# A change to a kernel

A Trainium2 kernel in raw Bass. Each change is traced through the code before it is run; then its result is given, and at the end why.

## The inputs

The reference program's inputs, by name, type and shape:

~~~text
x: float32 [32, 64, 512]
ctx_4096: float32 [32, 64, 512]
g_xattn: float32 [1]
g_ffn: float32 [1]
L0_xattn_Wq: float32 [4096, 512]
L0_xattn_Wk: float32 [1024, 512]
L0_xattn_Wv: float32 [1024, 512]
L0_xattn_Wd: float32 [512, 4096]
L0_ffn_qweight: int32 [512, 384]
L0_ffn_weight_scale: float32 [512, 1]
L0_ffn_weight_zero_point: float32 [512, 1]
L0_ffn_bias: float32 [512]
~~~

## The kernel

This version passes the check below. Parts that the changes do not touch are left out, as marked.

~~~python
from contextlib import ExitStack
import concourse.bass as bass
from concourse import mybir
F32 = mybir.dt.float32
F16 = mybir.dt.float16
I32 = mybir.dt.int32
ALU = mybir.AluOpType
ACT = mybir.ActivationFunctionType
AX = mybir.AxisListType
P = 128
B, S, D = 32, 64, 512
HEADS, GROUPS, DK = 32, 8, 128
HPG = HEADS // GROUPS
KC = D // P
TOKENS = B * S
BT = 512
BLOCKS = TOKENS // BT
TILES = BT // P
BPB = BT // S
PAIRS = HPG // 2
HI, LO = 0, 1
PASSES = ((HI, HI), (HI, LO), (LO, HI))
UNITS = 10
LN_EPS = 1e-5
XN_SCALE = 2.0 ** 8
W_SCALE = 2.0 ** 12
Q_SCALE = 2.0 ** -15
K_SCALE = 2.0 ** -20
P_SCALE = 2.0 ** 10
AV_SCALE = 2.0 ** -10
SCORE_UNSCALE = 1.0 / (XN_SCALE * W_SCALE * Q_SCALE * W_SCALE * W_SCALE * K_SCALE) * DK ** -0.5
Y_UNSCALE = 1.0 / (W_SCALE * W_SCALE * K_SCALE * W_SCALE)
MASKED = -3.0e38
EXPONENT = 0x7F800000
RSQRT_MAGIC = 0x5F3759DF
def build(nc, x, ctxT, wqT, wkT, wvT, wdT, g_x, g_f, qw, w_scale, w_zero, bias, out):
    with ExitStack() as stack:
        def sb(name, shape, dt=F32):
            return stack.enter_context(nc.sbuf_tensor(name, shape, dt))
        def bank(name):
            return stack.enter_context(nc.psum_tensor(name, [P, BT], F32))
        def sem(name):
            return stack.enter_context(nc.semaphore(name))
# ... lines 44 to 67 left out
        ZERO_ROW, SCALE_ROW, BIAS_ROW = range(3)
# ... lines 69 to 98 left out
        rs = sb("rs", [P, 5, TILES])
        rs_t = sb("rs_t", [P, 2, TILES])
        rstd = sb("rstd", [P, TILES])
        x_sum = sb("x_sum", [P, TILES])
        pa = [bank("pa0"), bank("pa1")]
        py = [bank("py0"), bank("py1")]
        av = [bank("av0"), bank("av1")]
# ... lines 106 to 110 left out
        wqkv_ld = sem("wqkv_ld")
# ... lines 112 to 121 left out
        w_red_ok = sem("w_red_ok")
# ... lines 123 to 131 left out
        wv_hi, wv_lo = sem("wv_hi"), sem("wv_lo")
# ... lines 133 to 140 left out
        x_hi, x_lo = sem("x_hi"), sem("x_lo")
        xT_mm = sem("xT_mm")
        xT_ok = sem("xT_ok")
        q_mm, q_hi, q_lo = sem("q_mm"), sem("q_hi"), sem("q_lo")
        k_mm, k_hi, k_lo = sem("k_mm"), sem("k_hi"), sem("k_lo")
        v_mm, v_hi, v_lo = sem("v_mm"), sem("v_hi"), sem("v_lo")
# ... lines 147 to 161 left out
        f_zero, f_scaled, xb_ok, f_out = sem("f_zero"), sem("f_scaled"), sem("xb_ok"), sem("f_out")
        def wait(eng, s, count):
            if not isinstance(count, int) or count > 0:
                eng.wait_ge(s, count)
        def groups(eng, step):
            for tb in range(BLOCKS):
                step(0, tb, True, False)
            with eng.Fori(1, GROUPS - 1) as g:
                for tb in range(BLOCKS):
                    step(g, tb, False, False)
            for tb in range(BLOCKS):
                step(GROUPS - 1, tb, False, True)
        def following(g, tb):
            return (g, tb + 1, 4 * g + tb + 1) if tb + 1 < BLOCKS else (g + 1, 0, 4 * g + BLOCKS)
        def toks(tb):
            return slice(tb * BT, (tb + 1) * BT)
        block = stack.enter_context(nc.Block())
        @block.sync
        def _(sp):
            def load_x(tb):
                sp.dma_start(xacc[:, tb * TILES:(tb + 1) * TILES, :],
                             x[tb * TILES:(tb + 1) * TILES].rearrange("t p d -> p t d")).then_inc(x_ld[tb], 16)
            def load_ctx(tb):
                wait(sp, c_hi, tb - 1)
                wait(sp, c_lo, tb - 1)
                sp.dma_start(c_raw[:, tb % 2, :], ctxT[tb]).then_inc(c_ld[tb], 16)
            def load_qkv(g):
                sp.dma_start(raw_k[:, :, :], wkT[g].rearrange("p (k n) -> p k n", k=KC)).then_inc(wqkv_ld, 16)
                sp.dma_start(raw_q[:, :, :, :], wqT[g].rearrange("p (h k n) -> p h k n", h=HPG, k=KC)).then_inc(wqkv_ld, 16)
                sp.dma_start(raw_v[:, :, :], wvT[g].rearrange("p (k n) -> p k n", k=KC)).then_inc(wqkv_ld, 16)
            def load_d(g):
                sp.dma_start(raw_d[:, :, :], wdT[g].rearrange("p (h n) -> p h n", h=HPG)).then_inc(wd_ld, 16)
            def duplicate_v(m, par):
                sp.wait_ge(v_hi, m + 1)
# ... lines 196 to 198 left out
                        sp.dma_start(v_dup[half * S:(half + 1) * S, par, src::2, :, :],
                                     v_nat[src * S:(src + 1) * S, :, :, :]).then_inc(v_dup_ld[par], 16)
            load_x(0)
            load_ctx(0)
            load_qkv(0)
            sp.dma_start(gates[:, 0:1], g_x.partition_broadcast(P)).then_inc(g_ld, 16)
            sp.dma_start(gates[:, 1:2], g_f.partition_broadcast(P)).then_inc(g_ld, 16)
            load_d(0)
            load_x(1)
            load_ctx(1)
            load_x(2)
# ... lines 210 to 212 left out
            def step(g, tb, first, last):
# ... lines 214 to 216 left out
                if not last and tb == 0:
# ... lines 218 to 220 left out
                    sp.wait_ge(wk_lo, g + 1)
                    sp.wait_ge(wv_hi, g + 1)
                    sp.wait_ge(wv_lo, g + 1)
                    load_qkv(g + 1)
                    sp.wait_ge(wd_hi, 4 * (g + 1))
# ... lines 226 to 231 left out
                    sp.dma_start(ff_rows[:, ZERO_ROW, :], w_zero.partition_broadcast(P)).then_inc(ff_ld, 16)
                    sp.dma_start(ff_rows[:, SCALE_ROW, :], w_scale.partition_broadcast(P)).then_inc(ff_ld, 16)
                    sp.dma_start(ff_rows[:, BIAS_ROW, :], bias.partition_broadcast(P)).then_inc(ff_ld, 16)
                if last and tb > 0:
                    store(tb - 1)
                if not (last and tb == BLOCKS - 1):
                    duplicate_v(m, tbm % 2)
            def store(tb):
                for t in range(tb * TILES, (tb + 1) * TILES):
                    sp.wait_ge(f_out, t + 1)
                    sp.dma_start(out[t], xacc[:, t, :]).then_inc(stored, 16)
            groups(sp, step)
            store(BLOCKS - 1)
            sp.wait_ge(stored, 16 * BLOCKS * TILES)
        @block.gpsimd
        def _(pool):
            pool.memset(ident[:, :], 0.0).then_inc(const_0, 1)
            pool.memset(mask[:, :, :], 0.0).then_inc(const_0, 1)
            pool.wait_ge(const_0, 2)
            pool.affine_select(out=ident[:, :], in_=ident[:, :], compare_op=ALU.not_equal, fill=1.0, base=0,
                               pattern=[[-1, P]], channel_multiplier=1).then_inc(const_ok, 1)
            for half in range(2):
                pool.wait_ge(const_ok, half + 1)
                rows = mask[half * S:(half + 1) * S, 0, :]
                pool.affine_select(out=rows, in_=rows, compare_op=ALU.is_ge, fill=MASKED, base=0,
                                   pattern=[[-1, S]], channel_multiplier=1).then_inc(const_ok, 1)
            def reduce_ctx(tb):
                pool.wait_ge(c_max_ok, tb + 1)
                pool.partition_all_reduce(c_all[:, tb:tb + 1], c_max[:, tb:tb + 1], P,
                                          bass.bass_isa.ReduceOp.max).then_inc(c_red_ok, 1)
            def reduce_w(g):
                pool.wait_ge(w_max_ok, 4 * (g + 1))
                pool.sem_inc(w_max_seen, 1)
                pool.partition_all_reduce(w_all[:, :], w_max[:, :], P,
                                          bass.bass_isa.ReduceOp.max).then_inc(w_red_ok, 1)
            pool.wait_ge(const_ok, 3)
            reduce_ctx(0)
            pool.wait_ge(c_red_ok, 1)
            reduce_w(0)
            pool.wait_ge(w_red_ok, 1)
            reduce_ctx(1)
            def step(g, tb, first, last):
                if first and tb < 2:
                    reduce_ctx(tb + 2)
                if not last and tb == 1:
                    reduce_w(g + 1)
                if last and tb > 0:
                    residual(tb - 1)
            def residual(tb):
                for t in range(tb * TILES, (tb + 1) * TILES):
                    if t == 0:
                        pool.wait_ge(row_ok, 3)
                    pool.wait_ge(xn_ok, BLOCKS * TILES + t + 1)
                    pool.tensor_tensor(xacc[:, t, :], xacc[:, t, :], ff_rows[:, BIAS_ROW, :],
                                       ALU.add).then_inc(xb_ok, 1)
# ... lines 287 to 289 left out
        def _(act):
            def split_ctx(tb):
                act.wait_ge(c_ld[tb], 16)
                act.wait_ge(c_mul_ok, tb + 1)
                act.activation(cT[:, HI, :, toks(tb)], c_raw[:, tb % 2, :].rearrange("p (k n) -> p k n", k=KC),
                               ACT.Copy, scale=c_mul[:, tb:tb + 1]).then_inc(c_hi, 1)
            def split_wq(g, h):
                if h == 0:
                    act.wait_ge(w_mul_ok, g + 1)
                act.activation(wq[:, HI, h, :, :], raw_q[:, h, :, :], ACT.Copy,
                               scale=w_mul[:, 0:1]).then_inc(wq_hi, 1)
            def split_wk(g):
                act.wait_ge(w_mul_ok, g + 1)
                act.activation(wk[:, HI, :, :], raw_k[:, :, :], ACT.Copy, scale=w_mul[:, 1:2]).then_inc(wk_hi, 1)
            def split_wv(g):
                act.activation(wv[:, HI, :, :], raw_v[:, :, :], ACT.Copy, scale=w_mul[:, 2:3]).then_inc(wv_hi, 1)
            def split_wd(g):
                wait(act, y_mm, 16 * g)
                for h in range(HPG):
                    act.activation(wd[:, HI, h, :], raw_d[:, h, :], ACT.Copy, scale=w_mul[:, 3:4]).then_inc(wd_hi, 1)
            def q_part(m, h):
                act.wait_ge(q_mm, 4 * m + h + 1)
                act.activation(q[:, HI, :, h, :], pa[h % 2][:, :].rearrange("p (b s) -> p b s", b=BPB), ACT.Copy,
                               scale=Q_SCALE).then_inc(q_hi, 1)
            def k_part(m):
                act.wait_ge(k_mm, m + 1)
                act.activation(k[:, HI, :], pa[0][:, :], ACT.Copy, scale=K_SCALE).then_inc(k_hi, 1)
            def v_part(m, par):
                act.wait_ge(v_mm, m + 1)
                wait(act, v_dup_ld[1 - par], 32 * (m + par))
                act.activation(v_nat[:, :, HI, :], pa[1][:, :].rearrange("p (t n) -> p t n", t=TILES), ACT.Copy,
                               scale=K_SCALE).then_inc(v_hi, 1)
            def ln_hi(t, summed):
                act.wait_ge(xn_ok, t + 1)
                wait(act, xT_mm, t - 1)
                act.activation(xh[:, t % 2, HI, :], xn[:, t % 2, :], ACT.Copy,
                               accum_out=x_sum[:, t % TILES:t % TILES + 1] if summed else None).then_inc(x_hi, 1)
            def ln_out(t):
                act.wait_ge(xT_mm, t + 1)
                at = t % (BLOCKS * TILES) * P
                act.copy(xT[:, :, :, at:at + P],
                         av[t % 2][:, :].bitcast(F16).rearrange("p (c k n) -> p c k n", c=2, k=KC)).then_inc(xT_ok, 1)
            def exp(n, p):
                act.wait_ge(shifted, 2 * n + p + 1)
                act.activation(sc[:, p, :, :], sc[:, p, :, :], ACT.Exp).then_inc(exp_ok, 1)
            def p_part(n, p):
                act.wait_ge(norm_ok, 2 * n + p + 1)
                act.copy(pr[:, p, :, HI, :], sc[:, p, :, :]).then_inc(p_hi, 1)
            def p_transposed(n, p):
                act.wait_ge(pT_mm, 2 * n + p + 1)
                act.copy(pT[:, :, 2 * p:2 * p + 2, :],
                         pp[:, :].bitcast(F16).rearrange("p (b e s) -> p b e s", b=BPB, e=2)).then_inc(pT_ok, 1)
            def av_part(n, j):
                act.wait_ge(av_mm, 4 * n + j + 1)
                for bb in range(2):
                    at = (2 * j + bb) * S
                    last = act.activation(att[:, HI, :, at:at + S],
                                          av[j % 2][:, bb * 256:(bb + 1) * 256].rearrange("p (h s) -> p h s", h=HPG),
                                          ACT.Copy, scale=AV_SCALE)
                last.then_inc(av_hi, 1)
            def block_tiles(tb, base, summed):
                t0 = base + tb * TILES
                ln_hi(t0, summed)
                for t in range(t0 + 1, t0 + TILES):
                    ln_hi(t, summed)
                    ln_out(t - 1)
                ln_out(t0 + TILES - 1)
            act.wait_ge(g_ld, 32)
            act.activation(tg[:, :], gates[:, :], ACT.Tanh).then_inc(tanh_ok, 1)
            block_tiles(0, 0, False)
            for h in range(HPG):
                split_wq(0, h)
            split_wk(0)
            split_wv(0)
            split_ctx(0)
            for h in range(HPG):
                q_part(0, h)
            k_part(0)
            v_part(0, 0)
            split_ctx(1)
            block_tiles(1, 0, False)
            def step(g, tb, first, last):
                n = 4 * g + tb
                gm, tbm, m = following(g, tb)
                ahead = not (last and tb == BLOCKS - 1)
                if tb == 0:
                    if not first:
                        act.wait_ge(wd_ld, 16 * (g + 1))
                    split_wd(g)
                if ahead:
                    q_part(m, 0)
                    if tb == 2 and not last:
                        split_wq(g + 1, 0)
                exp(n, 0)
                if ahead:
                    q_part(m, 1)
                    if tb == 2 and not last:
                        split_wq(g + 1, 1)
                p_part(n, 0)
                exp(n, 1)
                if ahead:
                    q_part(m, 2)
                    if tb == 2 and not last:
                        split_wq(g + 1, 2)
                if last and tb > 0:
                    block_tiles(tb - 1, BLOCKS * TILES, True)
                p_part(n, 1)
                p_transposed(n, 0)
                if ahead:
                    q_part(m, 3)
                    if tb == 2 and not last:
                        split_wq(g + 1, 3)
                p_transposed(n, 1)
                if ahead:
                    k_part(m)
                    if tb == 2 and not last:
                        split_wk(g + 1)
                av_part(n, 0)
                av_part(n, 1)
                if ahead:
                    v_part(m, tbm % 2)
                    if tb == 2 and not last:
                        split_wv(g + 1)
                av_part(n, 2)
                av_part(n, 3)
                if first and tb < 2:
                    split_ctx(tb + 2)
                    block_tiles(tb + 2, 0, False)
            groups(act, step)
            block_tiles(BLOCKS - 1, BLOCKS * TILES, True)
        @block.vector
        def _(dve):
            def power_of_two(raw, guarded, pow2, inverse, factor, cols, red_ok, grd_ok, pow_ok, inv_ok_, mul_ok, count):
                dve.wait_ge(red_ok, count)
                dve.tensor_scalar(guarded[:, cols], raw[:, cols], 1e-30, None, ALU.max).then_inc(grd_ok, 1)
                dve.wait_ge(grd_ok, count)
                dve.tensor_scalar(pow2[:, cols].bitcast(I32), guarded[:, cols].bitcast(I32), EXPONENT, None,
# ... lines 427 to 429 left out
                dve.wait_ge(inv_ok_, count)
                dve.tensor_scalar(factor[:, cols], inverse[:, cols], W_SCALE, None, ALU.mult).then_inc(mul_ok, 1)
            def ctx_max(tb):
                dve.wait_ge(c_ld[tb], 16)
                dve.tensor_reduce(c_max[:, tb:tb + 1], c_raw[:, tb % 2, :], AX.X, ALU.max,
                                  apply_absolute_value=True).then_inc(c_max_ok, 1)
            def ctx_lo(tb):
                power_of_two(c_all, c_grd, c_pow, c_inv, c_mul, slice(tb, tb + 1),
                             c_red_ok, c_grd_ok, c_pow_ok, c_inv_ok, c_mul_ok, tb + 1)
# ... lines 439 to 443 left out
                                                    scalar=c_mul[:, tb:tb + 1], in1=cT[:, HI, kc, toks(tb)],
                                                    op0=ALU.mult, op1=ALU.subtract)
                last.then_inc(c_lo, 1)
            def weight_max(g):
                dve.wait_ge(wqkv_ld, 48 * (g + 1))
                for i, raw in enumerate((raw_q[:, :, :, :].rearrange("p h k n -> p (h k n)"),
                                         raw_k[:, :, :].rearrange("p k n -> p (k n)"),
                                         raw_v[:, :, :].rearrange("p k n -> p (k n)"),
                                         raw_d[:, :, :].rearrange("p h n -> p (h n)"))):
                    if i == 3:
                        dve.wait_ge(wd_ld, 16 * (g + 1))
                    dve.tensor_reduce(w_max[:, i:i + 1], raw, AX.X, ALU.max,
                                      apply_absolute_value=True).then_inc(w_max_ok, 1)
            def weight_scale(g):
                power_of_two(w_all, w_grd, w_pow, w_inv, w_mul, slice(0, 4),
                             w_red_ok, w_grd_ok, w_pow_ok, w_inv_ok, w_mul_ok, g + 1)
                for i in range(2):
                    dve.tensor_tensor(w_prod[:, i:i + 1], w_pow[:, 2 * i:2 * i + 1], w_pow[:, 2 * i + 1:2 * i + 2],
                                      ALU.mult).then_inc(w_prod_ok, 1)
                dve.wait_ge(w_mul_ok, g + 1)
# ... lines 464 to 477 left out
            def split_wq(g, h):
                dve.wait_ge(wq_hi, 4 * g + h + 1)
                lo_part(wq[:, LO, h, :, :], raw_q[:, h, :, :], w_mul[:, 0:1], wq[:, HI, h, :, :], wq_lo)
            def split_wk(g):
                dve.wait_ge(wk_hi, g + 1)
                lo_part(wk[:, LO, :, :], raw_k[:, :, :], w_mul[:, 1:2], wk[:, HI, :, :], wk_lo)
            def split_wv(g):
                dve.wait_ge(wv_hi, g + 1)
                lo_part(wv[:, LO, :, :], raw_v[:, :, :], w_mul[:, 2:3], wv[:, HI, :, :], wv_lo)
            def split_wd(g):
                for h in range(HPG):
                    dve.wait_ge(wd_hi, 4 * g + h + 1)
                    lo_part(wd[:, LO, h, :], raw_d[:, h, :], w_mul[:, 3:4], wd[:, HI, h, :], wd_lo)
            def q_part(m, h):
                dve.wait_ge(q_hi, 4 * m + h + 1)
                lo_part(q[:, LO, :, h, :], pa[h % 2][:, :].rearrange("p (b s) -> p b s", b=BPB), Q_SCALE,
                        q[:, HI, :, h, :], q_lo)
            def k_part(m):
                dve.wait_ge(k_hi, m + 1)
                lo_part(k[:, LO, :], pa[0][:, :], K_SCALE, k[:, HI, :], k_lo)
            def v_part(m):
                dve.wait_ge(v_hi, m + 1)
                lo_part(v_nat[:, :, LO, :], pa[1][:, :].rearrange("p (t n) -> p t n", t=TILES), K_SCALE,
                        v_nat[:, :, HI, :], v_lo)
# ... lines 502 to 512 left out
            def normalise(n, p):
                dve.wait_ge(exp_ok, 2 * n + p + 1)
                dve.tensor_reduce(row_sum[:, p, :], sc[:, p, :, :], AX.X, ALU.add).then_inc(sum_ok, 1)
                dve.wait_ge(sum_ok, 2 * n + p + 1)
                dve.reciprocal(row_inv[:, p, :], row_sum[:, p, :]).then_inc(inv_ok, 1)
                dve.wait_ge(inv_ok, 2 * n + p + 1)
                dve.scalar_tensor_tensor(out=sc[:, p, :, :], in0=sc[:, p, :, :], scalar=P_SCALE,
                                         in1=row_inv[:, p, :].unsqueeze(2).to_broadcast([P, BPB, S]),
                                         op0=ALU.mult, op1=ALU.mult).then_inc(norm_ok, 1)
            def p_part(n, p):
                dve.wait_ge(p_hi, 2 * n + p + 1)
                dve.tensor_tensor(pr[:, p, :, LO, :], sc[:, p, :, :], pr[:, p, :, HI, :],
                                  ALU.subtract).then_inc(p_lo, 1)
            def av_part(n, j):
                dve.wait_ge(av_hi, 4 * n + j + 1)
                for bb in range(2):
                    at = (2 * j + bb) * S
                    last = dve.scalar_tensor_tensor(
                        out=att[:, LO, :, at:at + S],
                        in0=av[j % 2][:, bb * 256:(bb + 1) * 256].rearrange("p (h s) -> p h s", h=HPG),
                        scalar=AV_SCALE, in1=att[:, HI, :, at:at + S], op0=ALU.mult, op1=ALU.subtract)
                last.then_inc(av_lo, 1)
            def y_part(n, tb, j):
                dve.wait_ge(y_mm, 4 * n + j + 1)
                t = tb * TILES + j
                dve.scalar_tensor_tensor(out=xacc[:, t, :], in0=py[j % 2][:, :], scalar=f_y[:, tb:tb + 1],
                                         in1=xacc[:, t, :], op0=ALU.mult, op1=ALU.add).then_inc(y_ok, 1)
# ... lines 540 to 592 left out
            def ffn_out(t):
                dve.wait_ge(f_mm, t + 1)
                dve.scalar_tensor_tensor(out=xs[:, t % 2, :], in0=ff_rows[:, ZERO_ROW, :],
                                         scalar=x_sum[:, t % TILES:t % TILES + 1],
                                         in1=py[t % 2][:, :], op0=ALU.mult, op1=ALU.add).then_inc(f_zero, 1)
                dve.wait_ge(f_zero, t + 1)
                dve.tensor_tensor(xs[:, t % 2, :], xs[:, t % 2, :], ff_rows[:, SCALE_ROW, :],
                                  ALU.mult).then_inc(f_scaled, 1)
                dve.wait_ge(f_scaled, t + 1)
                dve.wait_ge(xb_ok, t + 1)
                dve.tensor_tensor(xacc[:, t, :], xacc[:, t, :], xs[:, t % 2, :], ALU.add).then_inc(f_out, 1)
            ln_stats(0, False)
            for t in range(TILES):
                ln_tile(t)
            ctx_max(0)
            weight_max(0)
            weight_scale(0)
            for h in range(HPG):
                split_wq(0, h)
# ... lines 612 to 614 left out
            dve.wait_ge(tanh_ok, 1)
            dve.tensor_scalar(tgy[:, :], tg[:, 0:1], Y_UNSCALE, None, ALU.mult).then_inc(tgy_ok, 1)
            dve.wait_ge(tgy_ok, 1)
            ctx_max(1)
            for h in range(HPG):
                q_part(0, h)
            k_part(0)
            v_part(0)
            ctx_lo(1)
            ln_stats(1, False)
            for t in range(TILES, 2 * TILES):
                ln_tile(t)
            def step(g, tb, first, last):
                n = 4 * g + tb
                gm, tbm, m = following(g, tb)
                ahead = not (last and tb == BLOCKS - 1)
                reweigh = tb == 2 and not last
                if first:
                    if tb == 0:
                        dve.wait_ge(const_ok, 3)
                    unscale(g, slice(tb, tb + 1), 2 * (tb + 1))
                elif tb == 0:
                    unscale(g, slice(0, BLOCKS), 2 * BLOCKS + 2 * g)
                scores(n, tb, 0)
                if ahead:
                    q_part(m, 0)
                    if reweigh:
                        split_wq(g + 1, 0)
                scores(n, tb, 1)
                normalise(n, 0)
                if ahead:
                    q_part(m, 1)
                    if reweigh:
                        split_wq(g + 1, 1)
                p_part(n, 0)
                if last and tb > 0:
                    ln_stats(tb - 1, True)
                    for t in range(2):
                        ln_tile((BLOCKS + tb - 1) * TILES + t)
                normalise(n, 1)
                if ahead:
                    q_part(m, 2)
                    if reweigh:
                        split_wq(g + 1, 2)
                if last and tb > 0:
                    for t in range(2, TILES):
                        ln_tile((BLOCKS + tb - 1) * TILES + t)
                p_part(n, 1)
                if ahead:
                    q_part(m, 3)
                    if reweigh:
                        split_wq(g + 1, 3)
                    k_part(m)
                    if reweigh:
                        split_wk(g + 1)
                if tb == 0:
                    split_wd(g)
                if tb == 1 and not last:
                    weight_max(g + 1)
                if first and tb < 2:
                    ctx_max(tb + 2)
                av_part(n, 0)
                av_part(n, 1)
                if ahead:
                    v_part(m)
                    if reweigh:
                        split_wv(g + 1)
                if tb == 1 and not last:
                    weight_scale(g + 1)
                if last and tb == 0:
                    ffn_weights()
                av_part(n, 2)
                av_part(n, 3)
                if first and tb < 2:
                    ctx_lo(tb + 2)
                    ln_stats(tb + 2, False)
                if last and tb > 0:
                    for t in range(TILES):
                        ffn_out((tb - 1) * TILES + t)
                for j in range(TILES):
                    if first and tb < 2:
                        ln_tile((tb + 2) * TILES + j)
                    y_part(n, tb, j)
            groups(dve, step)
            ln_stats(BLOCKS - 1, True)
            for t in range(TILES):
                ln_tile((2 * BLOCKS - 1) * TILES + t)
            for t in range(TILES):
                ffn_out((BLOCKS - 1) * TILES + t)
        @block.tensor
        def _(pe):
            def product(out, stationary, moving, count):
                for i in range(count):
                    for a, b in PASSES:
                        last = pe.matmul(out, stationary(a, i), moving(b, i),
                                         start=(i == 0 and (a, b) == PASSES[0]),
                                         stop=(i == count - 1 and (a, b) == PASSES[-1]))
                return last
            def q_unit(gm, tbm, m, h, in_first):
                pe.wait_ge(wq_hi, 4 * gm + h + 1)
                pe.wait_ge(wq_lo, 4 * gm + h + 1)
                if h == 0:
                    if in_first:
                        pe.wait_ge(xT_ok, TILES * (tbm + 1))
                    wait(pe, k_hi, m)
                    wait(pe, k_lo, m)
# ... lines 721 to 723 left out
                else:
                    pe.wait_ge(q_hi, 4 * m + h - 1)
                    pe.wait_ge(q_lo, 4 * m + h - 1)
                product(pa[h % 2][:, :], lambda a, i: wq[:, a, h, i, :], lambda b, i: xT[:, b, i, toks(tbm)],
                        KC).then_inc(q_mm, 1)
            def k_unit(gm, tbm, m, in_first):
                pe.wait_ge(wk_hi, gm + 1)
                pe.wait_ge(wk_lo, gm + 1)
                if in_first:
                    pe.wait_ge(c_hi, tbm + 1)
                    pe.wait_ge(c_lo, tbm + 1)
                pe.wait_ge(q_hi, 4 * m + 3)
                pe.wait_ge(q_lo, 4 * m + 3)
                product(pa[0][:, :], lambda a, i: wk[:, a, i, :], lambda b, i: cT[:, b, i, toks(tbm)],
                        KC).then_inc(k_mm, 1)
            def v_unit(gm, tbm, m):
                pe.wait_ge(wv_hi, gm + 1)
                pe.wait_ge(wv_lo, gm + 1)
                pe.wait_ge(q_hi, 4 * m + 4)
                pe.wait_ge(q_lo, 4 * m + 4)
                for t in range(TILES):
                    at = tbm * BT + t * P
                    last = product(pa[1][:, t * P:(t + 1) * P], lambda a, i: cT[:, a, i, at:at + P],
                                   lambda b, i: wv[:, b, i, :], KC)
                last.then_inc(v_mm, 1)
            def score_unit(n, p):
                pe.wait_ge(q_hi, 4 * n + 2 * p + 2)
                pe.wait_ge(q_lo, 4 * n + 2 * p + 2)
                if p == 0:
                    pe.wait_ge(k_hi, n + 1)
                    pe.wait_ge(k_lo, n + 1)
                wait(pe, s_masked, 2 * n + p)
                for b in range(BPB):
                    for a, c in PASSES:
# ... lines 758 to 809 left out
            def ffn_unit(t, y_before):
                if t == 0:
                    pe.wait_ge(ffw_ok, 4)
                pe.wait_ge(xT_ok, BLOCKS * TILES + t + 1)
                if t % TILES < 2:
                    pe.wait_ge(y_ok, y_before)
                else:
                    pe.wait_ge(f_zero, t - 1)
                for i in range(KC):
                    for a in (HI, LO):
                        last = pe.matmul(py[t % 2][:, :], xT[:, a, i, t * P:(t + 1) * P], ff_w[:, i, :],
# ... lines 821 to 824 left out
                ln_transpose(t, 0)
            for h in range(HPG):
                q_unit(0, 0, 0, h, True)
            k_unit(0, 0, 0, True)
            v_unit(0, 0, 0)
            for t in range(TILES, 2 * TILES):
                ln_transpose(t, 0)
            def step(g, tb, first, last):
                n = 4 * g + tb
                gm, tbm, m = following(g, tb)
                ahead = not (last and tb == BLOCKS - 1)
                in_first = first and tbm > 0
                score_unit(n, 0)
                if ahead:
                    q_unit(gm, tbm, m, 0, in_first)
                score_unit(n, 1)
                if ahead:
                    q_unit(gm, tbm, m, 1, in_first)
                    q_unit(gm, tbm, m, 2, in_first)
                if last and tb > 0:
                    for t in range(TILES):
                        ln_transpose((BLOCKS + tb - 1) * TILES + t, 4 * n)
                p_transpose(n, 0)
                if ahead:
                    q_unit(gm, tbm, m, 3, in_first)
                p_transpose(n, 1)
                if ahead:
                    k_unit(gm, tbm, m, in_first)
                if first and tb > 0 and tb < 3:
                    pe.wait_ge(xT_ok, (tb + 2) * TILES)
                elif first and tb == 0:
                    pe.wait_ge(xT_ok, 2 * TILES)
                elif last and tb > 0:
                    pe.wait_ge(xT_ok, (BLOCKS + tb) * TILES)
                av_unit(n, tb % 2, 0)
                av_unit(n, tb % 2, 1)
                if ahead:
                    v_unit(gm, tbm, m)
                av_unit(n, tb % 2, 2)
                av_unit(n, tb % 2, 3)
                if last and tb > 0:
                    for t in range(TILES):
                        ffn_unit((tb - 1) * TILES + t, 4 * n)
                    pe.wait_ge(f_zero, tb * TILES)
                y_unit(g, n, 0)
                y_unit(g, n, 1)
                if first and tb < 2:
                    ln_transpose((tb + 2) * TILES, 4 * n + 4)
                y_unit(g, n, 2)
                if first and tb < 2:
                    ln_transpose((tb + 2) * TILES + 1, 4 * n + 4)
                y_unit(g, n, 3)
                if first and tb < 2:
                    ln_transpose((tb + 2) * TILES + 2, 4 * n + 4)
                    ln_transpose((tb + 2) * TILES + 3, 4 * n + 4)
            groups(pe, step)
            for t in range(TILES):
                ln_transpose((2 * BLOCKS - 1) * TILES + t, 4 * BLOCKS * GROUPS)
            for t in range((BLOCKS - 1) * TILES, BLOCKS * TILES):
                ffn_unit(t, 4 * BLOCKS * GROUPS)
def kernel(**inputs):
    import numpy as np
    import concourse.bacc as bacc
# ... lines 888 to 905 left out
    args = [nc.dram_tensor(f"in_{name}", v.shape, mybir.dt.from_np(v.dtype), kind="ExternalInput").ap()
            for name, v in laid.items()]
    result = nc.dram_tensor("out_x", (BLOCKS * TILES, P, D), F32, kind="ExternalOutput").ap()
# ... lines 909 to 912 left out
~~~

## The check

Each version is built for the chip and then run in the instruction-level simulator with its race detector on. The run must end, and the outputs must be finite and agree with the reference within bounds. A version can fail by a data race, a semaphore race, a deadlock, NaN or inf, wrong values, a read of memory that it has not written, or a refusal by the build. The simulator fills memory that was never written with NaN and refuses most reads of bytes that still belong to an earlier tile. The race detector takes semaphore waits and drains, with what follows from them, as order. Queue order serves between TensorE's matmuls and transposes, except in the row-tile case below; on another engine it does not order a compute instruction's write after an earlier compute instruction's read, whatever the distance. It also counts as data races, when nothing orders them, two engines on one PSUM bank and 32-partition quadrant, reads included; two matmuls from different row tiles of one tiling mode into one bank and quadrant; and two Pool instructions in which different Q7 cores both read or both write the same 16 partitions, the cores being counted from each operand's start partition. A wait on an engine's compute instruction covers its earlier compute instructions. Most reads of SBUF or PSUM bytes last written under another tensor's name are refused, padding included.

## Change 1, to the kernel above

~~~diff
--- before.py
+++ after.py
@@ -99,7 +99,7 @@
         rs = sb("rs", [P, 5, TILES])
         rs_t = sb("rs_t", [P, 2, TILES])
         rstd = sb("rstd", [P, TILES])
-        x_sum = sb("x_sum", [P, TILES])
+        x_sum = sb("x_sum", [P, BLOCKS * TILES])
         pa = [bank("pa0"), bank("pa1")]
         py = [bank("py0"), bank("py1")]
         av = [bank("av0"), bank("av1")]
@@ -199,11 +199,11 @@
                         sp.dma_start(v_dup[half * S:(half + 1) * S, par, src::2, :, :],
                                      v_nat[src * S:(src + 1) * S, :, :, :]).then_inc(v_dup_ld[par], 16)
             load_x(0)
-            load_ctx(0)
             load_qkv(0)
+            load_d(0)
             sp.dma_start(gates[:, 0:1], g_x.partition_broadcast(P)).then_inc(g_ld, 16)
             sp.dma_start(gates[:, 1:2], g_f.partition_broadcast(P)).then_inc(g_ld, 16)
-            load_d(0)
+            load_ctx(0)
             load_x(1)
             load_ctx(1)
             load_x(2)
@@ -232,8 +232,8 @@
                     sp.dma_start(ff_rows[:, ZERO_ROW, :], w_zero.partition_broadcast(P)).then_inc(ff_ld, 16)
                     sp.dma_start(ff_rows[:, SCALE_ROW, :], w_scale.partition_broadcast(P)).then_inc(ff_ld, 16)
                     sp.dma_start(ff_rows[:, BIAS_ROW, :], bias.partition_broadcast(P)).then_inc(ff_ld, 16)
-                if last and tb > 0:
-                    store(tb - 1)
+                if last and tb > 1:
+                    store(tb - 2)
                 if not (last and tb == BLOCKS - 1):
                     duplicate_v(m, tbm % 2)
             def store(tb):
@@ -241,6 +241,7 @@
                     sp.wait_ge(f_out, t + 1)
                     sp.dma_start(out[t], xacc[:, t, :]).then_inc(stored, 16)
             groups(sp, step)
+            store(BLOCKS - 2)
             store(BLOCKS - 1)
             sp.wait_ge(stored, 16 * BLOCKS * TILES)
         @block.gpsimd
@@ -265,15 +266,15 @@
                 pool.partition_all_reduce(w_all[:, :], w_max[:, :], P,
                                           bass.bass_isa.ReduceOp.max).then_inc(w_red_ok, 1)
             pool.wait_ge(const_ok, 3)
+            reduce_w(0)
+            pool.wait_ge(w_red_ok, 1)
             reduce_ctx(0)
             pool.wait_ge(c_red_ok, 1)
-            reduce_w(0)
-            pool.wait_ge(w_red_ok, 1)
             reduce_ctx(1)
             def step(g, tb, first, last):
-                if first and tb < 2:
-                    reduce_ctx(tb + 2)
-                if not last and tb == 1:
+                if first and tb in (1, 2):
+                    reduce_ctx(tb + 1)
+                if not last and tb == (2 if first else 1):
                     reduce_w(g + 1)
                 if last and tb > 0:
                     residual(tb - 1)
@@ -323,7 +324,7 @@
                 act.wait_ge(xn_ok, t + 1)
                 wait(act, xT_mm, t - 1)
                 act.activation(xh[:, t % 2, HI, :], xn[:, t % 2, :], ACT.Copy,
-                               accum_out=x_sum[:, t % TILES:t % TILES + 1] if summed else None).then_inc(x_hi, 1)
+                               accum_out=x_sum[:, t - BLOCKS * TILES:t - BLOCKS * TILES + 1] if summed else None).then_inc(x_hi, 1)
             def ln_out(t):
                 act.wait_ge(xT_mm, t + 1)
                 at = t % (BLOCKS * TILES) * P
@@ -354,67 +355,78 @@
                     ln_hi(t, summed)
                     ln_out(t - 1)
                 ln_out(t0 + TILES - 1)
+            def next_weights(g, part):
+                if part == 0:
+                    for h in range(HPG):
+                        split_wq(g, h)
+                else:
+                    split_wk(g)
+                    split_wv(g)
+            block_tiles(0, 0, False)
             act.wait_ge(g_ld, 32)
             act.activation(tg[:, :], gates[:, :], ACT.Tanh).then_inc(tanh_ok, 1)
-            block_tiles(0, 0, False)
-            for h in range(HPG):
-                split_wq(0, h)
-            split_wk(0)
-            split_wv(0)
+            next_weights(0, 0)
+            next_weights(0, 1)
             split_ctx(0)
-            for h in range(HPG):
-                q_part(0, h)
+            q_part(0, 0)
+            q_part(0, 1)
+            ln_hi(TILES, False)
+            q_part(0, 2)
+            ln_hi(TILES + 1, False)
+            ln_out(TILES)
+            q_part(0, 3)
+            ln_hi(TILES + 2, False)
+            ln_out(TILES + 1)
             k_part(0)
+            ln_hi(TILES + 3, False)
+            ln_out(TILES + 2)
             v_part(0, 0)
-            split_ctx(1)
-            block_tiles(1, 0, False)
+            ln_out(TILES + 3)
             def step(g, tb, first, last):
                 n = 4 * g + tb
                 gm, tbm, m = following(g, tb)
                 ahead = not (last and tb == BLOCKS - 1)
+                reweigh = tb == 2 and not last
+                ln = (tb + 2) * TILES if first and tb < 2 else (BLOCKS + tb - 1) * TILES if last and tb > 0 else None
+                if ahead:
+                    q_part(m, 0)
+                exp(n, 0)
                 if tb == 0:
                     if not first:
                         act.wait_ge(wd_ld, 16 * (g + 1))
                     split_wd(g)
                 if ahead:
-                    q_part(m, 0)
-                    if tb == 2 and not last:
-                        split_wq(g + 1, 0)
-                exp(n, 0)
-                if ahead:
                     q_part(m, 1)
-                    if tb == 2 and not last:
-                        split_wq(g + 1, 1)
                 p_part(n, 0)
                 exp(n, 1)
+                if first and tb < 3:
+                    split_ctx(tb + 1)
                 if ahead:
                     q_part(m, 2)
-                    if tb == 2 and not last:
-                        split_wq(g + 1, 2)
-                if last and tb > 0:
-                    block_tiles(tb - 1, BLOCKS * TILES, True)
                 p_part(n, 1)
+                if ahead:
+                    q_part(m, 3)
                 p_transposed(n, 0)
                 if ahead:
-                    q_part(m, 3)
-                    if tb == 2 and not last:
-                        split_wq(g + 1, 3)
+                    k_part(m)
                 p_transposed(n, 1)
-                if ahead:
-                    k_part(m)
-                    if tb == 2 and not last:
-                        split_wk(g + 1)
                 av_part(n, 0)
                 av_part(n, 1)
                 if ahead:
                     v_part(m, tbm % 2)
-                    if tb == 2 and not last:
-                        split_wv(g + 1)
                 av_part(n, 2)
+                if reweigh:
+                    next_weights(g + 1, 0)
+                if ln is not None:
+                    ln_hi(ln, last)
                 av_part(n, 3)
-                if first and tb < 2:
-                    split_ctx(tb + 2)
-                    block_tiles(tb + 2, 0, False)
+                if reweigh:
+                    next_weights(g + 1, 1)
+                if ln is not None:
+                    for t in range(ln + 1, ln + TILES):
+                        ln_hi(t, last)
+                        ln_out(t - 1)
+                    ln_out(ln + TILES - 1)
             groups(act, step)
             block_tiles(BLOCKS - 1, BLOCKS * TILES, True)
         @block.vector
@@ -444,12 +456,15 @@
                                                     scalar=c_mul[:, tb:tb + 1], in1=cT[:, HI, kc, toks(tb)],
                                                     op0=ALU.mult, op1=ALU.subtract)
                 last.then_inc(c_lo, 1)
-            def weight_max(g):
-                dve.wait_ge(wqkv_ld, 48 * (g + 1))
+            def weight_max(g, which):
+                if 0 in which:
+                    dve.wait_ge(wqkv_ld, 48 * (g + 1))
                 for i, raw in enumerate((raw_q[:, :, :, :].rearrange("p h k n -> p (h k n)"),
                                          raw_k[:, :, :].rearrange("p k n -> p (k n)"),
                                          raw_v[:, :, :].rearrange("p k n -> p (k n)"),
                                          raw_d[:, :, :].rearrange("p h n -> p (h n)"))):
+                    if i not in which:
+                        continue
                     if i == 3:
                         dve.wait_ge(wd_ld, 16 * (g + 1))
                     dve.tensor_reduce(w_max[:, i:i + 1], raw, AX.X, ALU.max,
@@ -593,7 +608,7 @@
             def ffn_out(t):
                 dve.wait_ge(f_mm, t + 1)
                 dve.scalar_tensor_tensor(out=xs[:, t % 2, :], in0=ff_rows[:, ZERO_ROW, :],
-                                         scalar=x_sum[:, t % TILES:t % TILES + 1],
+                                         scalar=x_sum[:, t:t + 1],
                                          in1=py[t % 2][:, :], op0=ALU.mult, op1=ALU.add).then_inc(f_zero, 1)
                 dve.wait_ge(f_zero, t + 1)
                 dve.tensor_tensor(xs[:, t % 2, :], xs[:, t % 2, :], ff_rows[:, SCALE_ROW, :],
@@ -604,8 +619,8 @@
             ln_stats(0, False)
             for t in range(TILES):
                 ln_tile(t)
+            weight_max(0, range(4))
             ctx_max(0)
-            weight_max(0)
             weight_scale(0)
             for h in range(HPG):
                 split_wq(0, h)
@@ -615,20 +630,21 @@
             dve.wait_ge(tanh_ok, 1)
             dve.tensor_scalar(tgy[:, :], tg[:, 0:1], Y_UNSCALE, None, ALU.mult).then_inc(tgy_ok, 1)
             dve.wait_ge(tgy_ok, 1)
+            q_part(0, 0)
+            ln_stats(1, False)
+            for h in range(1, HPG):
+                q_part(0, h)
+                ln_tile(TILES + h - 1)
+            k_part(0)
+            ln_tile(2 * TILES - 1)
+            v_part(0)
             ctx_max(1)
-            for h in range(HPG):
-                q_part(0, h)
-            k_part(0)
-            v_part(0)
-            ctx_lo(1)
-            ln_stats(1, False)
-            for t in range(TILES, 2 * TILES):
-                ln_tile(t)
             def step(g, tb, first, last):
                 n = 4 * g + tb
                 gm, tbm, m = following(g, tb)
                 ahead = not (last and tb == BLOCKS - 1)
                 reweigh = tb == 2 and not last
+                ln = (tb + 2) * TILES if first and tb < 2 else (BLOCKS + tb - 1) * TILES if last and tb > 0 else None
                 if first:
                     if tb == 0:
                         dve.wait_ge(const_ok, 3)
@@ -638,69 +654,63 @@
                 scores(n, tb, 0)
                 if ahead:
                     q_part(m, 0)
-                    if reweigh:
-                        split_wq(g + 1, 0)
                 scores(n, tb, 1)
                 normalise(n, 0)
                 if ahead:
                     q_part(m, 1)
-                    if reweigh:
-                        split_wq(g + 1, 1)
                 p_part(n, 0)
-                if last and tb > 0:
-                    ln_stats(tb - 1, True)
-                    for t in range(2):
-                        ln_tile((BLOCKS + tb - 1) * TILES + t)
+                if first and tb in (1, 2):
+                    ctx_max(tb + 1)
                 normalise(n, 1)
                 if ahead:
                     q_part(m, 2)
-                    if reweigh:
-                        split_wq(g + 1, 2)
-                if last and tb > 0:
-                    for t in range(2, TILES):
-                        ln_tile((BLOCKS + tb - 1) * TILES + t)
                 p_part(n, 1)
+                if first and tb < 3:
+                    ctx_lo(tb + 1)
+                if reweigh and not first:
+                    weight_scale(g + 1)
+                if last and tb > 1:
+                    for t in range(TILES):
+                        ffn_out((tb - 2) * TILES + t)
                 if ahead:
                     q_part(m, 3)
-                    if reweigh:
-                        split_wq(g + 1, 3)
-                    k_part(m)
-                    if reweigh:
-                        split_wk(g + 1)
                 if tb == 0:
                     split_wd(g)
-                if tb == 1 and not last:
-                    weight_max(g + 1)
-                if first and tb < 2:
-                    ctx_max(tb + 2)
+                if ahead:
+                    k_part(m)
+                if reweigh and first:
+                    weight_max(g + 1, range(4))
+                if ln is not None:
+                    ln_stats(ln // TILES % BLOCKS, last)
                 av_part(n, 0)
                 av_part(n, 1)
                 if ahead:
                     v_part(m)
+                if reweigh and first:
+                    weight_scale(g + 1)
+                for j in range(TILES):
+                    if ln is not None:
+                        ln_tile(ln + j)
+                    y_part(n, tb, j)
+                    if j < 2:
+                        av_part(n, j + 2)
+                    if tb == 1 and not first and not last:
+                        weight_max(g + 1, ((0,), (1, 2), (3,), ())[j])
                     if reweigh:
-                        split_wv(g + 1)
-                if tb == 1 and not last:
-                    weight_scale(g + 1)
+                        if j < 2:
+                            split_wq(g + 1, 2 * j)
+                            split_wq(g + 1, 2 * j + 1)
+                        elif j == 2:
+                            split_wk(g + 1)
+                            split_wv(g + 1)
                 if last and tb == 0:
                     ffn_weights()
-                av_part(n, 2)
-                av_part(n, 3)
-                if first and tb < 2:
-                    ctx_lo(tb + 2)
-                    ln_stats(tb + 2, False)
-                if last and tb > 0:
-                    for t in range(TILES):
-                        ffn_out((tb - 1) * TILES + t)
-                for j in range(TILES):
-                    if first and tb < 2:
-                        ln_tile((tb + 2) * TILES + j)
-                    y_part(n, tb, j)
             groups(dve, step)
             ln_stats(BLOCKS - 1, True)
             for t in range(TILES):
                 ln_tile((2 * BLOCKS - 1) * TILES + t)
-            for t in range(TILES):
-                ffn_out((BLOCKS - 1) * TILES + t)
+            for t in range((BLOCKS - 2) * TILES, BLOCKS * TILES):
+                ffn_out(t)
         @block.tensor
         def _(pe):
             def product(out, stationary, moving, count):
@@ -736,16 +746,18 @@
                 pe.wait_ge(q_lo, 4 * m + 3)
                 product(pa[0][:, :], lambda a, i: wk[:, a, i, :], lambda b, i: cT[:, b, i, toks(tbm)],
                         KC).then_inc(k_mm, 1)
-            def v_unit(gm, tbm, m):
-                pe.wait_ge(wv_hi, gm + 1)
-                pe.wait_ge(wv_lo, gm + 1)
-                pe.wait_ge(q_hi, 4 * m + 4)
-                pe.wait_ge(q_lo, 4 * m + 4)
-                for t in range(TILES):
+            def v_unit(gm, tbm, m, tiles):
+                if 0 in tiles:
+                    pe.wait_ge(wv_hi, gm + 1)
+                    pe.wait_ge(wv_lo, gm + 1)
+                    pe.wait_ge(q_hi, 4 * m + 4)
+                    pe.wait_ge(q_lo, 4 * m + 4)
+                for t in tiles:
                     at = tbm * BT + t * P
                     last = product(pa[1][:, t * P:(t + 1) * P], lambda a, i: cT[:, a, i, at:at + P],
                                    lambda b, i: wv[:, b, i, :], KC)
-                last.then_inc(v_mm, 1)
+                if TILES - 1 in tiles:
+                    last.then_inc(v_mm, 1)
             def score_unit(n, p):
                 pe.wait_ge(q_hi, 4 * n + 2 * p + 2)
                 pe.wait_ge(q_lo, 4 * n + 2 * p + 2)
@@ -813,8 +825,7 @@
                 pe.wait_ge(xT_ok, BLOCKS * TILES + t + 1)
                 if t % TILES < 2:
                     pe.wait_ge(y_ok, y_before)
-                else:
-                    pe.wait_ge(f_zero, t - 1)
+                wait(pe, f_zero, t - 1)
                 for i in range(KC):
                     for a in (HI, LO):
                         last = pe.matmul(py[t % 2][:, :], xT[:, a, i, t * P:(t + 1) * P], ff_w[:, i, :],
@@ -825,15 +836,19 @@
                 ln_transpose(t, 0)
             for h in range(HPG):
                 q_unit(0, 0, 0, h, True)
+                if h >= 2:
+                    ln_transpose(TILES + h - 2, 0)
             k_unit(0, 0, 0, True)
-            v_unit(0, 0, 0)
-            for t in range(TILES, 2 * TILES):
-                ln_transpose(t, 0)
+            ln_transpose(TILES + 2, 0)
+            v_unit(0, 0, 0, range(TILES))
+            ln_transpose(TILES + 3, 0)
             def step(g, tb, first, last):
                 n = 4 * g + tb
                 gm, tbm, m = following(g, tb)
                 ahead = not (last and tb == BLOCKS - 1)
                 in_first = first and tbm > 0
+                ln = (tb + 2) * TILES if first and tb < 2 else (BLOCKS + tb - 1) * TILES if last and tb > 0 else None
+                ffn = last and tb > 1
                 score_unit(n, 0)
                 if ahead:
                     q_unit(gm, tbm, m, 0, in_first)
@@ -841,47 +856,48 @@
                 if ahead:
                     q_unit(gm, tbm, m, 1, in_first)
                     q_unit(gm, tbm, m, 2, in_first)
-                if last and tb > 0:
+                if ffn:
                     for t in range(TILES):
-                        ln_transpose((BLOCKS + tb - 1) * TILES + t, 4 * n)
+                        ffn_unit((tb - 2) * TILES + t, 4 * n)
+                if ahead:
+                    q_unit(gm, tbm, m, 3, in_first)
                 p_transpose(n, 0)
                 if ahead:
-                    q_unit(gm, tbm, m, 3, in_first)
+                    k_unit(gm, tbm, m, in_first)
                 p_transpose(n, 1)
                 if ahead:
-                    k_unit(gm, tbm, m, in_first)
-                if first and tb > 0 and tb < 3:
-                    pe.wait_ge(xT_ok, (tb + 2) * TILES)
-                elif first and tb == 0:
-                    pe.wait_ge(xT_ok, 2 * TILES)
-                elif last and tb > 0:
-                    pe.wait_ge(xT_ok, (BLOCKS + tb) * TILES)
+                    v_unit(gm, tbm, m, range(TILES // 2))
+                if first and tb < 3:
+                    pe.wait_ge(xT_ok, (tb + 2) * TILES if tb < 2 else BLOCKS * TILES)
+                elif last and tb > 1:
+                    pe.wait_ge(xT_ok, (BLOCKS + tb - 1) * TILES)
                 av_unit(n, tb % 2, 0)
                 av_unit(n, tb % 2, 1)
                 if ahead:
-                    v_unit(gm, tbm, m)
+                    v_unit(gm, tbm, m, range(TILES // 2, TILES))
+                if ffn:
+                    pe.wait_ge(f_zero, (tb - 1) * TILES)
+                y_unit(g, n, 0)
                 av_unit(n, tb % 2, 2)
+                y_unit(g, n, 1)
                 av_unit(n, tb % 2, 3)
-                if last and tb > 0:
-                    for t in range(TILES):
-                        ffn_unit((tb - 1) * TILES + t, 4 * n)
-                    pe.wait_ge(f_zero, tb * TILES)
-                y_unit(g, n, 0)
-                y_unit(g, n, 1)
-                if first and tb < 2:
-                    ln_transpose((tb + 2) * TILES, 4 * n + 4)
+                if ln is not None:
+                    ln_transpose(ln, 4 * n + 4)
                 y_unit(g, n, 2)
-                if first and tb < 2:
-                    ln_transpose((tb + 2) * TILES + 1, 4 * n + 4)
+                if ln is not None:
+                    ln_transpose(ln + 1, 4 * n + 4)
                 y_unit(g, n, 3)
-                if first and tb < 2:
-                    ln_transpose((tb + 2) * TILES + 2, 4 * n + 4)
-                    ln_transpose((tb + 2) * TILES + 3, 4 * n + 4)
+                if ln is not None:
+                    ln_transpose(ln + 2, 4 * n + 4)
+                    ln_transpose(ln + 3, 4 * n + 4)
             groups(pe, step)
-            for t in range(TILES):
-                ln_transpose((2 * BLOCKS - 1) * TILES + t, 4 * BLOCKS * GROUPS)
+            for t in range((BLOCKS - 2) * TILES, (BLOCKS - 1) * TILES):
+                ffn_unit(t, 4 * BLOCKS * GROUPS)
             for t in range((BLOCKS - 1) * TILES, BLOCKS * TILES):
-                ffn_unit(t, 4 * BLOCKS * GROUPS)
+                ln_transpose(BLOCKS * TILES + t, 4 * BLOCKS * GROUPS)
+                if t > (BLOCKS - 1) * TILES:
+                    ffn_unit(t - 1, 4 * BLOCKS * GROUPS)
+            ffn_unit(BLOCKS * TILES - 1, 4 * BLOCKS * GROUPS)
 def kernel(**inputs):
     import numpy as np
     import concourse.bacc as bacc
~~~

### Trace

1. Hunks in order.
 - `x_sum` grows to 16 columns.
 - SP: `load_d(0)` moves ahead of `load_ctx(0)`. `store` lags two blocks, with `store(BLOCKS - 2)` added at the tail.
 - Pool: `reduce_w(0)` goes first. `reduce_ctx(tb + 1)` runs at first tb 1 and 2, and `reduce_w` at tb 2 in the first group.
 - ACT `ln_hi`: the accumulator column becomes `t - BLOCKS * TILES`.
 - ACT order: `next_weights` is new, the prologue interleaves `q_part` and `ln_hi`, and `split_ctx(tb + 1)` sits after `exp(n, 1)`. Weight splits and layer-norm tiles move to the end of the step.
 - DVE: `weight_max` is split by `which`. `ffn_out` reads `x_sum[:, t:t + 1]`. The prologue loses `ctx_lo(1)`. `ctx_lo(tb + 1)` follows `p_part(n, 1)`. `ffn_out` lags to tb > 1, and `av_part` 2 and 3 go between `y_part` calls.
 - - PE: `v_unit` takes `tiles`, `ffn_unit` calls `wait(pe, f_zero, t - 1)` for every tile, and units are reordered in the prologue, the step and the tail.

2. `x_sum`. Writer: ACT with t = 16..31, columns 0..15. Reader: `ffn_out(t)` with t = 0..15, column t. Tile 16 writes column 0, `ffn_out(0)` reads column 0; tile 31 matches column 15. Order runs from `x_hi` through the transpose, `xT_ok` and `f_mm`, as far as printed. Growth is 12 floats per partition. Nothing is wrong here.

3. SP loads. Each of the moved loads has its own semaphore (`c_ld[0]`, `wd_ld`, `g_ld`), so order on the queue decides no count. `load_ctx` waits are 0 or negative for tb 0 and 1. The stores wait `f_out` t + 1 in tile order, blocks 0 and 1 at tb 2 and 3, then 2 and 3. Counts agree.

4. Prologue on ACT, DVE and PE. DVE runs `q_part(0, 1)`, then `ln_tile(4)`; ACT runs `ln_hi(4)` right after `q_part(0, 1)`, waiting `xT_mm` 3, already met by tiles 0..3. `ln_hi(6)` waits `xT_mm` 5, met by the PE transpose of tile 4 after `q_unit` 2. `ln_hi(7)` waits 6, the transpose of tile 5 after `q_unit` 3, which itself needs `q_hi` 2. No circle in the printed lines; the bodies of `ln_tile` and `ln_transpose` are left out.

5. The context split in the first step. Question: does `c_mul_ok` reach the count that ACT needs before ACT must serve DVE?
 ACT at g = 0, tb = 0, n = 0, m = 1, in order: `q_part(1, 0)`, `exp(0, 0)`, `split_wd(0)`, `q_part(1, 1)`, `p_part(0, 0)`, `exp(0, 1)`, then `if first and tb < 3: split_ctx(tb + 1)`, i.e. `split_ctx(1)`, then `q_part(1, 2)` and `p_part(0, 1)`.
 `split_ctx(1)` contains `act.wait_ge(c_mul_ok, tb + 1)`, which is `c_mul_ok` >= 2.

6. Who raises `c_mul_ok`. `power_of_two` ends with `.then_inc(mul_ok, 1)`, and only `ctx_lo` passes `c_mul_ok`, with one increment per call. The prologue's explicit `ctx_lo(1)` is deleted by the diff. Unprinted lines 612 to 614 are unchanged and precede that deleted call in the passing code; block 0's call has to lie there, as `k_unit(0, ...)` waits `c_lo` >= 1. That gives 1. A call for block 1 there would have made the printed one a second increment for block 1, with `c_lo` and `c_mul_ok` out of step with `tb + 1`. So the value is 1 when the step begins.

7. DVE at the same step: `scores(0, 0, 0)`, `q_part(1, 0)`, `scores(0, 0, 1)`, `normalise(0, 0)`, `q_part(1, 1)`, `p_part(0, 0)`, `normalise(0, 1)`, `q_part(1, 2)`, `p_part(0, 1)`, and only then `if first and tb < 3: ctx_lo(tb + 1)`.
 `q_part(1, 2)` opens with `dve.wait_ge(q_hi, 4 * m + h + 1)` = 7. `q_hi` is raised only by ACT's `q_part`, once per head. Before `split_ctx(1)` ACT has run four in the prologue and two in this step, so `q_hi` = 6. The seventh is ACT's `q_part(1, 2)`, queued after `split_ctx(1)`.
 Circle: ACT holds at `c_mul_ok` >= 2, needing DVE's `ctx_lo(1)`; DVE holds at `q_hi` >= 7, needing ACT's `q_part(1, 2)`. The Trainium skill states that ScalarE and VectorE queues are strict FIFO, so neither passes its wait. If that wait were absent, `p_part(0, 1)` on DVE waits `p_hi` 2, also queued on ACT behind `split_ctx(1)`.

8. Could another engine open it? Pool only raises `c_red_ok` through `reduce_ctx(1)`, which its prologue runs; that feeds `ctx_lo(1)` but does not raise `c_mul_ok`. PE raises `q_mm` but not `q_hi`. SP raises neither `c_mul_ok` nor `q_hi`. `groups` calls `step(0, 0, True, False)` first on both engines, so no earlier trip supplies the count. The circle is there on every schedule.

9. Remaining places, briefly. Weight rescaling at tb 2: ACT `next_weights(g + 1, 0)` follows `av_part(n, 2)`; DVE has done `weight_scale` before its `y_part` loop, and `split_wq` there waits `wq_hi`. PE has `av_unit` 2 ahead of the wait, so this is sound. `wq` is overwritten after ACT's `q_part(m, 3)` has waited the last `q_mm` of the group.

10. Layer norm in the y loop: `ln_hi(ln)` needs ACT past `av_part(n, 2)`, fed by PE `av_unit` 2 after `y_unit` 0. `ln_hi(ln + 1)` needs `av_unit` 3 after `y_unit` 1. DVE's `y_part` 0 and `av_part` 2 lie between, and no circle shows; `y_unit`'s own waits are left out.

11. The tail on PE. `ffn_unit(10)` waits `f_zero` >= 9, but `ffn_out(0..7)` give 8. The ninth, `ffn_out(8)`, follows `ln_tile(28..31)` on DVE. ACT's `ln_hi(30)` waits `xT_mm` 29, the transpose of tile 28, which PE queues after `ffn_unit(11)`. The LO halves of tiles 28 to 31 (`x_lo`) have no printed writer, and the only place open for them on DVE is inside `ln_tile`, so `ln_tile(31)` would need `x_hi` 32. That is a second likely circle, resting partly on an unseen body.

12. Weighing. The circle of steps 5 to 8 is shown by printed waits and increments, is met in the very first step, and does not depend on timing. The tail circle would come much later. No data race or refusal was found that comes ahead of it. The forecast is that ACT and DVE stop on each other in the first step, and the run does not end.

Verdict before the run: it deadlocks (chance of passing: 3 in 100).

### Result

The version deadlocked.

~~~text
DeadlockException: Deadlock detected!
simulate(): machine quiescent with 24 timeline(s) still parked — deadlock:
  core 0 I-1296: parked on SemWait { wait: SyncWait { sync_type: semaphore, id: 154, ant_name: Some("q_hi"), wait_mode: sem_ge_imm, wait_value: Some(7), wait_reg: None }, receive_overhead_ns: 7 }
  core 0 I-261: parked on SemWait { wait: SyncWait { sync_type: semaphore, id: 137, ant_name: Some("c_max_ok"), wait_mode: sem_ge_imm, wait_value: Some(3), wait_reg: None }, receive_overhead_ns: 35 }
  core 0 I-3085: parked on SemWait { wait: SyncWait { sync_type: semaphore, id: 143, ant_name: Some("c_hi"), wait_mode: sem_ge_imm, wait_value: Some(2), wait_reg: None }, receive_overhead_ns: 12 }
  core 0 I-395: parked on SemWait { wait: SyncWait { sync_type: semaphore, id: 142, ant_name: Some("c_mul_ok"), wait_mode: sem_ge_imm, wait_value: Some(2), wait_reg: None }, receive_overhead_ns: 8 }
[cut]
~~~

## Trying a fix

Step 7 found it: I-1296 is DVE's `q_hi` 7, I-395 is ACT's `c_mul_ok` 2; the message is cut. ACT's `split_ctx` must follow `p_part(n, 1)`, matching DVE. The PE tail in step 11, likely a second circle, needs its transposes before `ffn_unit(8)` to match DVE.

~~~diff
--- before.py
+++ after.py
@@ -400,9 +400,9 @@
                 p_part(n, 0)
                 exp(n, 1)
+                if ahead:
+                    q_part(m, 2)
+                p_part(n, 1)
                 if first and tb < 3:
                     split_ctx(tb + 1)
-                if ahead:
-                    q_part(m, 2)
-                p_part(n, 1)
                 if ahead:
                     q_part(m, 3)
@@ -892,11 +892,8 @@
                     ln_transpose(ln + 3, 4 * n + 4)
             groups(pe, step)
-            for t in range((BLOCKS - 2) * TILES, (BLOCKS - 1) * TILES):
-                ffn_unit(t, 4 * BLOCKS * GROUPS)
             for t in range((BLOCKS - 1) * TILES, BLOCKS * TILES):
                 ln_transpose(BLOCKS * TILES + t, 4 * BLOCKS * GROUPS)
-                if t > (BLOCKS - 1) * TILES:
-                    ffn_unit(t - 1, 4 * BLOCKS * GROUPS)
-            ffn_unit(BLOCKS * TILES - 1, 4 * BLOCKS * GROUPS)
+            for t in range((BLOCKS - 2) * TILES, BLOCKS * TILES):
+                ffn_unit(t, 4 * BLOCKS * GROUPS)
 def kernel(**inputs):
     import numpy as np
~~~

ACT now supplies `q_hi` 7 and `p_hi` 2 before it asks for `c_mul_ok` 2, so DVE reaches `ctx_lo(1)`. At the tail, PE transposes tiles 28 to 31 before `ffn_unit(10)` asks for `f_zero` 9, so DVE can reach `ffn_out(8)`. No count or buffer changes. The remaining risk is a race or a circle in left-out bodies, most likely around `xs` or the `ctxT` loads. A pass is more likely than not. Chance of passing: 70 in 100.

The patched version passed the check.

The pass confirms that moving `split_ctx` lets the first step proceed and that the new tail completes; the patched version was not run on a chip. The first hunk cures the printed circle. The tail hunk leans on the left-out `ln_tile`, and no run tested it alone. "needs its transposes before `ffn_unit(8)`" asks too much: only from `ffn_unit(10)` does `f_zero` exceed 8. The patch gives up the change's interleaving of `ffn_unit` with the transposes in the PE tail.

## Why change 1 failed

The deciding rule is in the Trainium skill's PSUM page: ScalarE and VectorE queues are strict FIFO, so a parked wait also holds every increment queued behind it.

Before the change, ACT's `split_ctx(1)` and DVE's `ctx_lo(1)` both stood in the prologue, after all four `q_part(0, h)` on each engine, and neither needed an increment queued behind the other. On a chip the same waits would hang (not run).

The trace in hindsight. The forecast was right. Steps 5 to 7 decided it, and their counts hold.

Step 6 inferred block 0's `ctx_lo` from left-out lines; the parked wait on `c_mul_ok` agrees with it. Step 11 leaned on the unseen `ln_tile`, and the failing run stopped long before the tail, so that circle stays likely. Its printed counts hold: `ffn_unit(10)` asks `f_zero` 9 with 8 given, and `ln_hi(30)` asks `xT_mm` 29.

The patched version does not have it: PE queues the transposes of tiles 28 to 31 ahead of `ffn_unit(8)` to `ffn_unit(15)`, the order in which DVE runs `ln_tile` and `ffn_out`. Its pass does not show that the old tail would have stopped.

To carry over. When a reordering moves a wait on one in-order engine or its producer on another, list both queues with semaphore values wherever their order differs: the first trip, the repeated trips and the tail. Check that nothing ahead of the producer needs, directly or through a third engine, an increment queued behind the wait.
